# A change to a kernel

A Trainium2 kernel in raw Bass. Each change is traced through the code before it is run; then its result is given, and at the end why.

## The inputs

From the reference program:

~~~python
kernel_name = 'mk_macaron_d1_jaxref_r8_1c05da'
_drawn_inputs = setup_inputs
def setup_inputs(seed: int=0):
    np.random.seed(seed)
    _w = jnp.asarray
    def _L0_attn_setup():
        import jax, jax.numpy as jnp
        import numpy as np
        LR = 0.001
        def _mlp(params, h):
            W1, b1, W2, b2 = params
            return jax.nn.silu(h @ W1 + b1) @ W2 + b2
        key = jax.random.key(seed)
        ks = jax.random.split(key, 6)
        B, S, D = (8, 256, 128)
        sc = 1.0 / np.sqrt(D)
        x = jax.random.normal(ks[0], (B, S, D), dtype=jnp.float32)
        W_Q = jax.random.normal(ks[1], (D, D), dtype=jnp.float32) * sc
        W_KV = jax.random.normal(ks[2], (D, 2 * D), dtype=jnp.float32) * sc
        W1 = jax.random.normal(ks[3], (D, D), dtype=jnp.float32) * sc
        b1 = jnp.zeros((D,), dtype=jnp.float32)
        W2 = jax.random.normal(ks[4], (D, D), dtype=jnp.float32) * sc
        b2 = jnp.zeros((D,), dtype=jnp.float32)
        return {'x': x, 'W_Q': W_Q, 'W_KV': W_KV, 'W1': W1, 'b1': b1, 'W2': W2, 'b2': b2}
    _L0_attn_in = _L0_attn_setup()
    def _L0_ffn_setup():
        import jax, jax.numpy as jnp
        import numpy as np
        TOP_K = 2
        def _mlp(x, w_fc, w_proj):
            return jnp.square(jax.nn.relu(x @ w_fc.T)) @ w_proj.T
        key = jax.random.key(seed)
        ks = jax.random.split(key, 6)
        B, S, D, E = (4, 256, 128, 8)
        d_ff = 4 * D
        x = jax.random.normal(ks[0], (B, S, D), dtype=jnp.float32)
        router_w = jax.random.normal(ks[1], (E, D), dtype=jnp.float32) * 0.02
        w_fc = jax.random.normal(ks[2], (E, d_ff, D), dtype=jnp.float32) * 0.02
        w_proj = jax.random.normal(ks[3], (E, D, d_ff), dtype=jnp.float32) * 0.02
        shared_fc = jax.random.normal(ks[4], (d_ff, D), dtype=jnp.float32) * 0.02
        shared_proj = jax.random.normal(ks[5], (D, d_ff), dtype=jnp.float32) * 0.02
        return {'x': x, 'router_w': router_w, 'w_fc': w_fc, 'w_proj': w_proj, 'shared_fc': shared_fc, 'shared_proj': shared_proj}
    _L0_ffn_in = _L0_ffn_setup()
    _d = {'L0_attn_x': _L0_attn_in['x'], 'L0_attn_W_Q': _L0_attn_in['W_Q'], 'L0_attn_W_KV': _L0_attn_in['W_KV'], 'L0_attn_W1': _L0_attn_in['W1'], 'L0_attn_b1': _L0_attn_in['b1'], 'L0_attn_W2': _L0_attn_in['W2'], 'L0_attn_b2': _L0_attn_in['b2'], 'L0_ffn_router_w': _L0_ffn_in['router_w'], 'L0_ffn_w_fc': _L0_ffn_in['w_fc'], 'L0_ffn_w_proj': _L0_ffn_in['w_proj'], 'L0_ffn_shared_fc': _L0_ffn_in['shared_fc'], 'L0_ffn_shared_proj': _L0_ffn_in['shared_proj']}
    _x0 = _d['L0_attn_x']
    _d['L0_attn_x'] = jax.random.normal(jax.random.fold_in(jax.random.key(seed), 1), (2, 1024, 128), dtype=_x0.dtype)
    del _x0
    return _d
def setup_inputs(seed=0):
    import zlib
    import numpy as np
    out = dict(_drawn_inputs(seed))
    spreads = {'L0_attn_b1': (0.0, 0.1), 'L0_attn_b2': (0.0, 0.1)}
    factors = {'L0_attn_W_KV': 4.576,
     'L0_ffn_router_w': 3.979,
     'L0_ffn_w_fc': 3.785,
     'L0_ffn_w_proj': 3.454}
    for name, (base, spread) in spreads.items():
        noise = np.random.default_rng([zlib.crc32(name.encode()), seed]).standard_normal(out[name].shape)
        drawn = base * np.exp(spread * noise) if base else spread * noise
        out[name] = jnp.asarray(drawn.astype(out[name].dtype))
    for name, factor in factors.items():
        out[name] = (out[name] * factor).astype(out[name].dtype)
    return out
~~~

## The kernel

This version passes the check below. Parts that the changes do not touch are left out, as marked.

~~~python
from contextlib import ExitStack
import concourse.bass as bass
from concourse import mybir
ALU = mybir.AluOpType
ACT = mybir.ActivationFunctionType
AX = mybir.AxisListType
F32 = mybir.dt.float32
F32R = mybir.dt.float32r
I32 = mybir.dt.int32
U32 = mybir.dt.uint32
P = 128
B = 2
S = 1024
T = B * S
STEPS = P // B
NBLK = T // P
GRP = 4
NG = NBLK // GRP
COLS = GRP * P
E = 8
# ... lines 21 to 24 left out
PAIR = 2
NPAIR = NBLK // PAIR
PCOLS = PAIR * P
# ... lines 28 to 30 left out
ITERS = 7
PASSES = PAIR * ITERS
FIRST = 3
FILL = 5 * (PASSES - 4)
TOL = 3e-5
LR = 1e-3
GRAD = LR * 2.0 / (B * P)
EPS = 1e-5
def mk_macaron(nc, x, wq, wkv, w1, b1, w2, w2t, b2, router, experts, out):
    with ExitStack() as ctx:
        def sb(name, shape, dt=F32):
            return ctx.enter_context(nc.sbuf_tensor(name, shape, dt))
# ... lines 43 to 46 left out
        bank = [psum(f"bank{i}") for i in range(8)]
        res = sb("res", [P, NBLK, P])
        ln = sb("ln", [P, NBLK, P])
        ln_t = sb("ln_t", [P, T])
        w_hi = sb("w_hi", [P, E + 1, 2, FJ * P], F32R)
        w_lo = sb("w_lo", [P, E + 1, 2, FJ * P], F32R)
        stage = sb("stage", [P, (E + 1) * 2 * FJ * P])
        router_sb = sb("router_sb", [P, E])
        wq_sb = sb("wq_sb", [P, P])
        wkv_sb = sb("wkv_sb", [P, 2 * P])
        w1_sb = sb("w1_sb", [P, P])
        w2_sb = sb("w2_sb", [P, P])
        w2t_sb = sb("w2t_sb", [P, P])
        b1_sb = sb("b1_sb", [P, 1])
        b2_sb = sb("b2_sb", [P, 1])
        ident = sb("ident", [P, P])
# ... lines 63 to 65 left out
        ones = sb("ones", [P, 64])
        stats = sb("stats", [P, NBLK, 6])
# ... lines 68 to 77 left out
        topif = sb("topif", [P, NBLK, 8])
        pick = sb("pick", [P, NBLK, E])
        comb = sb("comb", [P, NBLK, E])
        root = sb("root", [P, NBLK, E + 1])
        ln1 = sb("ln1", [P, PAIR, P])
        k_new = sb("k_new", [P, PCOLS])
# ... lines 84 to 86 left out
        xs_full = sb("xs_full", [P, 2, PCOLS])
# ... lines 88 to 91 left out
        relu_p, sq_p, hi_p, lo_p = (v[:].rearrange("p b (a n) -> p (b a) n", n=PCOLS)
# ... lines 93 to 96 left out
        unused = sb("unused", [P, 1])
        k_t, v_t = stage[:, 0:T], stage[:, T:2 * T]
        k_rows = stage[:, 2 * T:3 * T].rearrange("p (b d) -> p b d", d=P)
        kk = stage[:, 3 * T:4 * T].rearrange("p (b d) -> p b d", d=P)
        krow_now = sb("krow_now", [P, P])
        v_now = sb("v_now", [P, P])
        sg = sb("sg", [P, P])
        a_t = sb("a_t", [P, P])
# ... lines 105 to 111 stand in the diff
        ee = sb("ee", [P, P])
        slope_u = sb("slope_u", [P, P])
        slope = sb("slope", [P, P])
        gap = sb("gap", [P, 2, P])
        gap_sq = sb("gap_sq", [P, 4, P])
        norms_now = sb("norms_now", [P, 4])
        norms = sb("norms", [P, 4])
# ... lines 119 to 150 left out
        res_done = sem("res_done")
# ... lines 152 to 161 left out
        p_outT_copied = sem("p_outT_copied")
# ... lines 163 to 167 left out
        kv_mm_done = sem("kv_mm_done")
        kk_mm_done = sem("kk_mm_done")
        kk_done = sem("kk_done")
        krows_copied = sem("krows_copied")
        kcol_done = sem("kcol_done")
        kcopy_done = sem("kcopy_done")
        vcol_done = sem("vcol_done")
        kT_done = sem("kT_done")
        know_done = sem("know_done")
        vnow_done = sem("vnow_done")
# ... lines 178 to 192 left out
        erows_done = sem("erows_done")
        half_done = sem("half_done")
        slope_done = sem("slope_done")
        da_done = sem("da_done")
        d_done = sem("d_done")
        upd_done = sem("upd_done")
        params_done = sem("params_done")
        gap_done = sem("gap_done")
        gap_step = sem("gap_step")
# ... lines 202 to 221 left out
        s_params = sem("s_params")
# ... lines 223 to 233 left out
        def col(block):
            return bass.ds(block * P, P)
# ... lines 236 to 244 left out
        def norm_stats(dve, at, g):
            for b in range(g * GRP, (g + 1) * GRP):
                last = nc.vector.bn_stats(stats[:, b, :], res[:, b, :])
# ... lines 248 to 250 left out
        def norm_moments(dve, at, g, stats_there):
            dve.wait_ge(dve_step, stats_there)
            for b in range(g * GRP, (g + 1) * GRP):
                last = nc.vector.bn_aggr(mv[:, b, :], stats[:, b, :])
# ... lines 255 to 263 left out
        def route(dve, at, f):
# ... lines 265 to 276 left out
            for b in range(NBLK):
                last = nc.vector.max(top[:, b, :], probs[:, b, :])
            dve_link(dve, last, at)
            for b in range(NBLK):
                last = nc.vector.max_index(topi[:, b, :], top[:, b, :], probs[:, b, :])
# ... lines 282 to 292 left out
            for k, dst in enumerate((comb, pick)):
                last = nc.vector.tensor_tensor(dst[:], iota_e[:], topif[:, :, k:k + 1].to_broadcast(n3), ALU.is_equal)
            dve_link(dve, last, at)
            for k, dst in enumerate((comb, pick)):
                last = nc.vector.tensor_tensor(dst[:], dst[:], root_top[:, :, k:k + 1].to_broadcast(n3), ALU.mult)
# ... lines 298 to 314 left out
        def pe_route(pe, f):
            for g in range(NG + 1):
                if g < NG:
# ... lines 318 to 321 left out
                    for b in range(GRP):
                        last = nc.tensor.transpose(bank[g % 2][:, b * P:(b + 1) * P], ln[:, g * GRP + b, :], ident[:])
                    last.then_inc(lnT_done, 1)
                if g:
                    pe.wait_ge(lnT_copied, f * NG + g)
                    for b in range((g - 1) * GRP, g * GRP):
                        last = nc.tensor.matmul(bank[6][:, b * E:(b + 1) * E], ln_t[:, b * P:(b + 1) * P],
                                                router_sb[:], start=True, stop=True)
            last.then_inc(logits_done, 1)
        def pe_ffn(pe):
            with pe.Fori(0, NG) as g:
                n0 = g * NHID
                def scaled_transposes(k):
                    pe.wait_ge(xs_done, g * (E + 1) + (k + 1))
                    for b in range(GRP):
                        last = nc.tensor.transpose(bank[4][:, b * P:(b + 1) * P], xs[:, k % 2, b, :], ident[:])
# ... lines 338 to 360 left out
        def pe_out_rows(pe, u, cols=out_t[:]):
            pe.wait_ge(outT_copied, u + 2)
            pe.wait_ge(res_done, u + 1)
            for b in range(GRP):
                last = nc.tensor.transpose(bank[5][:, b * P:(b + 1) * P], cols[:, b * P:(b + 1) * P], ident[:])
            last.then_inc(out_rows_done, 1)
        def act_ffn(act, f):
# ... lines 368 to 375 left out
            with act.Fori(0, NG) as g:
                n0 = g * NHID
                def transposed(k):
                    act.wait_ge(xsT_done, g * (E + 1) + (k + 1 + 2))
                    nc.scalar.copy(xs_hi[:, k % 2, :], bank[4][:]).then_inc(xsT_hi, 1)
# ... lines 381 to 400 left out
        def fill(s):
# ... lines 402 to 404 left out
            s, slots = s - FIRST, FILL - FIRST
            return order[len(order) * s // slots:len(order) * (s + 1) // slots] if 0 <= s < slots else []
        def hidden_of(slots):
            return [m for s in slots for kind, m in fill(s) if kind == "hid"]
# ... lines 409 to 416 stand in the diff
            for s in slots:
                if s == 0:
                    scaled_transposes(0)
                for kind, m in fill(s):
                    k, j = divmod(m, FJ)
                    if kind == "hid":
                        if j == 0:
                            pe.wait_ge(p_xsT_lo, n * (E + 1) + (k + 1))
# ... lines 425 to 430 stand in the diff
                        if j == 0 and k < E:
                            scaled_transposes(k + 1)
# ... lines 433 to 438 stand in the diff
                                     lo_p[:, m % PBUFS, :], m == 0, m == NHID - 1).then_inc(p_out_mm_done, 1)
        def act_fill(act, n, slots):
            def transposed(k):
                act.wait_ge(p_xsT_done, n * (E + 1) + (k + 1 + 2))
                nc.scalar.copy(xs_full[:, k % 2, :], bank[7][:, 0:PCOLS])
                nc.scalar.copy(xs_hi[:, k % 2, 0:PCOLS], bank[7][:, 0:PCOLS]).then_inc(p_xsT_hi, 1)
# ... lines 445 to 449 left out
            if 0 in slots:
                transposed(0)
            for m in hidden_of(slots):
# ... lines 453 to 455 left out
                nc.scalar.activation(relu_p[:, m % PBUFS, :], bank[4 + m % PBANKS][:, 0:PCOLS],
# ... lines 457 to 463 left out
        def dve_fill(dve, n, slots):
            for m in hidden_of(slots):
                dve.wait_ge(p_relu_done, n * NHID + (m + 1 + PBANKS))
                dve.wait_ge(p_lo_done, n * NHID + (m + 1))
                nc.vector.tensor_tensor(sq_p[:, m % PBUFS, :], relu_p[:, m % PBUFS, :], relu_p[:, m % PBUFS, :],
                                        ALU.mult).then_inc(p_sq_done, 1)
        def pool_pair(pool, n):
            def scale(k):
                pool.wait_ge(p_xsT_done, n * (E + 1) + (k + 1 + (k == 0)))
                nc.gpsimd.tensor_tensor(xs[:, k % 2, 0:PAIR], ln[:, bass.ds(n * PAIR, PAIR), :],
                                        root[:, bass.ds(n * PAIR, PAIR), k:k + 1].to_broadcast([P, PAIR, P]),
                                        ALU.mult).then_inc(p_xs_done, 1)
            def rest_of_transposed(k):
                pool.wait_ge(p_xsT_hi, n * (E + 1) + (k + 1))
                nc.gpsimd.tensor_tensor(xs_lo[:, k % 2, 0:PCOLS], xs_full[:, k % 2, :],
                                        xs_hi[:, k % 2, 0:PCOLS].bitcast(F32), ALU.subtract).then_inc(p_xsT_lo, 1)
# ... lines 480 to 484 left out
            for m in range(NHID):
# ... lines 486 to 488 left out
                elif j == 0 and k < E:
# ... lines 490 to 493 left out
                nc.gpsimd.tensor_tensor(lo_p[:, m % PBUFS, :], sq_p[:, m % PBUFS, :],
                                        hi_p[:, m % PBUFS, :].bitcast(F32), ALU.subtract).then_inc(p_lo_done, 1)
        def act_next(act, n, part):
            cols = bass.ds(n * PCOLS, PCOLS)
            if part == "out":
                act.wait_ge(p_out_mm_done, n * NHID + (NHID + PBUFS))
                nc.scalar.mul(out_t[:, 0:PCOLS], bank[6][:, 0:PCOLS], 0.5).then_inc(p_outT_copied, 1)
            elif part == "ln":
# ... lines 502 to 513 stand in the diff
                for b in range(PAIR):
                    last = nc.tensor.transpose(bank[7][:, b * P:(b + 1) * P], out_t[:, b * P:(b + 1) * P], ident[:])
                last.then_inc(p_out_rows_done, 1)
            elif part == "ln":
                pe.wait_ge(ln1_done, n + 1)
# ... lines 519 to 540 stand in the diff
            def link(ins):
                step[0] += 1
                ins.then_inc(p_norm_step, 1)
                dve.wait_ge(p_norm_step, n * NORM_STEPS + step[0])
            step = [at.get(part, 0)]
            if part == "res":
                dve.wait_ge(p_out_rows_done, n + 1)
                rows = res[:].rearrange("p b d -> p (b d)")[:, bass.ds(n * PCOLS, PCOLS)]
                link(nc.vector.tensor_tensor(rows, rows, bank[7][:, 0:PCOLS], ALU.add))
            elif part == "stats":
                for b in range(PAIR):
                    last = nc.vector.bn_stats(stats[:, b, :], res[:, bass.ds(n * PAIR + b, 1), :]
                                              .rearrange("p a d -> p (a d)"))
                link(last)
            elif part == "aggr":
                for b in range(PAIR):
                    last = nc.vector.bn_aggr(mv[:, b, :], stats[:, b, :])
                link(last)
            elif part == "seed":
                link(nc.vector.tensor_scalar(X, mv[:, 0:PAIR, 1], EPS, None, ALU.add))
                link(nc.vector.tensor_scalar(Z.bitcast(I32), X.bitcast(I32), 1, None, ALU.logical_shift_right))
                link(nc.vector.tensor_scalar(Y.bitcast(I32), Z.bitcast(I32), -1.0, float(0x5F3759DF),
                                             ALU.mult, ALU.add))
            elif part.startswith("newton"):
                link(nc.vector.tensor_tensor(Z, X, Y, ALU.mult))
                link(nc.vector.scalar_tensor_tensor(Z, Z, -0.5, Y, ALU.mult, ALU.mult))
                link(nc.vector.scalar_tensor_tensor(Y, Z, 1.5, Y, ALU.add, ALU.mult))
            elif part == "ln":
                for b in range(PAIR):
                    last = nc.vector.tensor_scalar(ln1[:, b, :], res[:, bass.ds(n * PAIR + b, 1), :]
                                                   .rearrange("p a d -> p (a d)"), mv[:, b, 0:1], rs_y[:, b:b + 1],
# ... lines 572 to 578 stand in the diff
                nc.vector.tensor_copy(k_t[:, bass.ds(n * PCOLS, PCOLS)], k_new[:]).then_inc(kcopy_done, 1)
            elif part == "kk":
                dve.wait_ge(kk_mm_done, n + 1)
                nc.vector.scalar_tensor_tensor(
                    kk[:, bass.ds(n * PAIR, PAIR), :], bank[4][:, 0:PCOLS].rearrange("p (b d) -> p b d", d=P), 1.0,
# ... lines 584 to 589 stand in the diff
        W = 2 * FJ * P
        block = ctx.enter_context(nc.Block())
        @block.sync
        def _(sp):
            for b in range(B):
                sp.dma_start(res[b * STEPS:(b + 1) * STEPS, :, :],
# ... lines 596 to 599 left out
            for dst, src in ((wkv_sb, wkv), (wq_sb, wq)):
# ... lines 601 to 606 left out
            sp.wait_ge(res_done, 2 * NG + 1)
            for b in range(B):
                sp.dma_start(out[b].rearrange("(c t) d -> t c d", t=STEPS),
                             res[b * STEPS:(b + 1) * STEPS, :, :]).then_inc(stored, 16)
            sp.wait_ge(stored, 16 * B)
        @block.gpsimd
        def _(pool):
            nc.gpsimd.memset(ident[:], 0.0)
            nc.gpsimd.memset(nmask[:], -1.0)
# ... lines 616 to 621 stand in the diff
            nc.gpsimd.iota(iota_e[:], pattern=[[0, NBLK], [1, E]], base=0, channel_multiplier=0,
                           allow_small_or_imprecise_dtypes=True)
            nc.gpsimd.affine_select(out=ident[:], in_=ident[:], compare_op=ALU.not_equal, fill=1.0, base=0,
                                    pattern=[[-1, P]], channel_multiplier=1).then_inc(consts_made, 1)
# ... lines 626 to 634 left out
            for k in range(E + 1):
                pool.wait_ge(w_hi_done, k + 1)
                nc.gpsimd.tensor_tensor(w_lo[:, k].rearrange("p a n -> p (a n)"), stage[:, k * W:(k + 1) * W],
                                        w_hi[:, k].rearrange("p a n -> p (a n)").bitcast(F32),
                                        ALU.subtract).then_inc(w_lo_done, 1)
            pool.wait_ge(root_done, 1)
            with pool.Fori(0, NPAIR) as n:
                pool_pair(pool, n)
            pool.wait_ge(root_done, 2)
            with pool.Fori(0, NG) as g:
                def scale(k):
                    pool.wait_ge(xsT_done, g * (E + 1) + (k + 1 + (k == 0)))
                    nc.gpsimd.tensor_tensor(xs[:, k % 2], ln[:, bass.ds(g * GRP, GRP), :],
                                            root[:, bass.ds(g * GRP, GRP), k:k + 1].to_broadcast([P, GRP, P]),
                                            ALU.mult).then_inc(xs_done, 1)
                for k in range(3):
                    scale(k)
                for m in range(1, NHID, 2):
# ... lines 653 to 655 left out
                    nc.gpsimd.tensor_tensor(hid_lo[:, m % BUFS, :], sq[:, m % BUFS, :],
                                            hid_hi[:, m % BUFS, :].bitcast(F32),
                                            ALU.subtract).then_inc(lo_odd_done, 1)
# ... lines 659 to 662 left out
        def _(act):
            act.sem_inc(relu_done, BUFS)
            act.sem_inc(outT_copied, 1)
            act.sem_inc(p_relu_done, PBANKS)
            act.sem_inc(p_outT_copied, 1)
            act.sem_inc(krows_copied, 1)
            for k in range(E + 1):
                act.wait_ge(w_in[k], 16)
                nc.scalar.copy(w_hi[:, k].rearrange("p a n -> p (a n)"),
# ... lines 672 to 678 stand in the diff
                        if point == "e" and u in range(T // PCOLS):
                            act.wait_ge(q_done, u + 1)
                            nc.scalar.copy(ln_t[:, u * PCOLS:(u + 1) * PCOLS],
                                           bank[4 + u % 2][:, 0:PCOLS]).then_inc(q_copied, 1)
                        return
                    act_fill(act, n, {"a": (5 * t,), "slope": (5 * t + 1,),
                                      "e": (5 * t + 2, 5 * t + 3, 5 * t + 4)}[point])
                    for part in {(PASSES - 4, "a"): ("out",), (PASSES - 1, "a"): ("ln",),
                                 (PASSES - 1, "slope"): ("k",)}.get((t, point), ()):
# ... lines 688 to 696 stand in the diff
                        act.wait_ge(h_done, n1)
                        nc.scalar.activation(a_t[:], bank[0][:, 0:P], ACT.Silu, bias=b1_sb[:]).then_inc(a_done, 1)
                        if i == 0:
                            act.wait_ge(half_done, c + 1)
                        nc.scalar.activation(th[:], bank[0][:, 0:P], ACT.Tanh, bias=b1_half[:],
                                             scale=0.5).then_inc(th_done, 1)
# ... lines 703 to 724 stand in the diff
            act.wait_ge(flag_done, 1)
            ok = act.value_load(flag[0:1, 0:1], min_val=0, max_val=1)
            with act.If(ok == 0):
                act.wait_ge(params_in, 16 * 12)
                with act.Fori(0, NBLK) as c:
                    act.wait_ge(s_upd, c * STEPS + 1)
                    nc.scalar.copy(krow_now[:], k_rows[:, bass.ds(c, 1), :].rearrange("p a d -> p (a d)"))\
                      .then_inc(s_know, 1)
                    with act.Fori(0, STEPS) as t:
                        n1 = c * STEPS + t + 1
                        act.wait_ge(s_h, n1)
                        nc.scalar.activation(sg[:], bank[0][:, 0:P], ACT.Sigmoid, bias=b1_sb[:]).then_inc(s_sg, 1)
                        act.wait_ge(s_aT, n1)
                        nc.scalar.copy(a_rows[:], bank[5][:, 0:P]).then_inc(s_arows, 1)
                        act.wait_ge(s_slopeT, n1)
                        nc.scalar.copy(slope_rows[:], bank[7][:, 0:P]).then_inc(s_sloperows, 1)
                act.wait_ge(s_params, 5 * S + 1)
            for g in range(NG):
                act.wait_ge(qh_done, g + 1)
                nc.scalar.activation(q_hid[g], bank[g][:], ACT.Silu, bias=b1_sb[:]).then_inc(qa_done, 1)
            for g in range(NG):
# ... lines 746 to 748 left out
                nc.scalar.activation(q_out[:, g % 2, :], bank[QY_BANK[g]][:], ACT.Identity,
                                     bias=b2_sb[:]).then_inc(outT_copied, 1)
            act_ffn(act, 1)
        @block.vector
        def _(dve):
# ... lines 754 to 765 stand in the diff
                        return
# ... lines 767 to 783 stand in the diff
                        side(t, "start")
                        dve.wait_ge(a_done, n1)
                        dve.wait_ge(th_done, n1)
                        nc.vector.scalar_tensor_tensor(slope_u[:], a_t[:], 1.0, th[:], ALU.subtract,
                                                       ALU.mult).then_inc(slope_step, 1)
                        dve.wait_ge(slope_step, n1)
                        nc.vector.scalar_tensor_tensor(slope[:], slope_u[:], 1.0, a_t[:], ALU.subtract,
                                                       ALU.subtract).then_inc(slope_done, 1)
                        side(t, "y")
                        if i == 0:
                            dve.wait_ge(vnow_done, c + 1)
                        dve.wait_ge(y_done, n1)
                        nc.vector.scalar_tensor_tensor(e_t[:], bank[1][:, 0:P], GRAD, v_now[:], ALU.mult,
                                                       ALU.subtract).then_inc(e_done, 1)
                        if i < ITERS - 1:
# ... lines 799 to 830 stand in the diff
                stats_there = norm_stats(dve, at, g)
            for g in range(NG):
                norm_moments(dve, at, g, stats_there)
# ... lines 834 to 853 stand in the diff
            with dve.If(ok == 0):
                dve.wait_ge(params_in, 16 * 12)
                with dve.Fori(0, NBLK) as c:
                    with dve.Fori(0, STEPS) as t:
                        n = c * STEPS + t
                        own = rowmask[:, bass.ds(t, 1)]
                        dve.wait_ge(s_params, 5 * n + 1)
                        nc.vector.tensor_scalar(v_now[:], v_t[:, col(c)], b2_sb[:], GRAD, ALU.subtract,
                                                ALU.mult).then_inc(s_step, 1)
                        dve.wait_ge(s_step, 3 * n + 1)
                        dve.wait_ge(s_sg, n + 1)
                        silu_rest(a_t[:], bank[0][:, 0:P], b1_sb[:], sg[:]).then_inc(s_a, 1)
                        dve.wait_ge(s_y, n + 1)
                        nc.vector.scalar_tensor_tensor(e_t[:], bank[1][:, 0:P], GRAD, v_now[:], ALU.mult,
                                                       ALU.subtract).then_inc(s_e, 1)
                        dve.wait_ge(s_a, n + 1)
                        nc.vector.scalar_tensor_tensor(slope_u[:], sg[:], 1.0, a_t[:], ALU.subtract,
                                                       ALU.mult).then_inc(s_step, 1)
                        dve.wait_ge(s_step, 3 * n + 2)
                        nc.vector.tensor_tensor(slope[:], sg[:], slope_u[:], ALU.subtract).then_inc(s_slope, 1)
                        dve.wait_ge(s_eT, n + 1)
                        nc.vector.tensor_scalar(ed_rows[:, 0, 0, :], bank[6][:, 0:P], own, None,
                                                ALU.mult).then_inc(s_ed, 1)
                        dve.wait_ge(s_da, n + 1)
                        dve.wait_ge(s_sloperows, n + 1)
                        nc.vector.tensor_tensor(ed_rows[:, 1, 1, :], bank[2][:, 0:P], slope_rows[:],
                                                ALU.mult).then_inc(s_step, 1)
                        dve.wait_ge(s_step, 3 * n + 3)
                        nc.vector.tensor_scalar(ed_rows[:, 0, 1, :], ed_rows[:, 1, 1, :], own, None,
                                                ALU.mult).then_inc(s_ed, 1)
# ... lines 884 to 896 left out
            with dve.Fori(0, NG) as g:
# ... lines 898 to 909 left out
                for m in range(NHID):
# ... lines 911 to 914 left out
                    nc.vector.tensor_tensor(sq[:, m % BUFS, :], relu[:, m % BUFS, :], relu[:, m % BUFS, :],
                                            ALU.mult).then_inc(sq_done, 1)
# ... lines 917 to 922 left out
        def _(pe):
            pe.sem_inc(out_mm_done, BUFS)
            pe.sem_inc(xsT_done, 2)
            for starts_at_1 in (out_rows_done, upd_done, s_upd):
                pe.sem_inc(starts_at_1, 1)
            pe.wait_ge(consts_made, 2 + B)
            pe.wait_ge(weights_in, 16)
            pe.sem_inc(p_out_mm_done, PBUFS)
            pe.sem_inc(p_xsT_done, 2)
            def queries(u):
                if u >= 2:
                    pe.wait_ge(q_copied, u - 1)
                nc.tensor.matmul(bank[4 + u % 2][:, 0:PCOLS], wq_sb[:], ln_t[:, u * PCOLS:(u + 1) * PCOLS],
                                 start=True, stop=True).then_inc(q_done, 1)
            def scan_pair(b, n):
                def side(t, *slots):
                    if n is None:
                        if slots[0] == 3 and t - 2 in range(T // PCOLS):
# ... lines 941 to 962 stand in the diff
                            pe.wait_ge(erows_done, c * ITERS + i)
# ... lines 964 to 969 stand in the diff
                            pe.wait_ge(th_done, n1)
                            mm(bank[0], a_t[:], a_t[:]).then_inc(aa_mm_done, 1)
                        side(t, 1)
                        pe.wait_ge(arows_done, n1)
                        pe.wait_ge(slope_done, n1)
                        nc.tensor.transpose(bank[3][:, P:2 * P], slope[:], ident[:]).then_inc(slopeT_done, 1)
                        if i:
                            mm(bank[2], ee[:], a_rows[:], stop=False)
                        side(t, 2)
                        pe.wait_ge(e_done, n1)
                        mm(bank[2], e_t[:], w2t_sb[:], start=(i == 0)).then_inc(da_done, 1)
                        if i < ITERS - 1:
                            mm(bank[1], e_t[:], e_t[:]).then_inc(ee_mm_done, 1)
                        pe.wait_ge(sloperows_done, n1)
# ... lines 984 to 1013 stand in the diff
            pe.wait_ge(flag_done, 1)
            ok = pe.value_load(flag[0:1, 0:1], min_val=0, max_val=1)
            with pe.If(ok == 0):
                pe.wait_ge(params_in, 16 * 12)
                with pe.Fori(0, NBLK) as c:
                    with pe.Fori(0, STEPS) as t:
                        pe.wait_ge(s_know, c + 1)
                        n = c * STEPS + t
                        pe.wait_ge(s_params, 5 * n + 1)
                        mm(bank[0], w1_sb[:], k_t[:, col(c)]).then_inc(s_h, 1)
                        pe.wait_ge(s_a, n + 1)
                        mm(bank[1], w2_sb[:], a_t[:]).then_inc(s_y, 1)
                        nc.tensor.transpose(bank[5][:, 0:P], a_t[:], ident[:]).then_inc(s_aT, 1)
                        pe.wait_ge(s_e, n + 1)
                        mm(bank[2], e_t[:], w2t_sb[:]).then_inc(s_da, 1)
                        nc.tensor.transpose(bank[6][:, 0:P], e_t[:], ident[:]).then_inc(s_eT, 1)
                        pe.wait_ge(s_slope, n + 1)
                        nc.tensor.transpose(bank[7][:, 0:P], slope[:], ident[:]).then_inc(s_slopeT, 1)
                        pe.wait_ge(s_arows, n + 1)
                        pe.wait_ge(s_ed, 2 * n + 2)
                        mm(bank[3], a_rows[:], ed_rows[:, 0, 0, :])
                        mm(bank[4], ed_rows[:, 0, 0, :], a_rows[:])
                        nc.tensor.matmul(bank[6][:, 0:1], ed_rows[:, 0, 0, :], ones[:, 0:1], start=True, stop=True)
                        mm(bank[0], krow_now[:], ed_rows[:, 0, 1, :])
                        nc.tensor.matmul(bank[5][:, 0:1], ed_rows[:, 0, 1, :], ones[:, 0:1], start=True,
                                         stop=True).then_inc(s_upd, 1)
                pe.wait_ge(s_params, 5 * S + 1)
            pe.wait_ge(q_copied, T // PCOLS)
# ... lines 1042 to 1080 left out
~~~

## The check

Each version is built for the chip and then run in the instruction-level simulator with its race detector on. The run must end, and the outputs must be finite and agree with the reference within bounds. A version can fail by a data race, a semaphore race, a deadlock, NaN or inf, wrong values, a read of memory that it has not written, or a refusal by the build. The simulator fills memory that was never written with NaN and refuses most reads of bytes that still belong to an earlier tile.

## Change 1, to the kernel above

~~~diff
--- before.py
+++ after.py
@@ -105,7 +105,7 @@
         a_rows = sb("a_rows", [P, P])
         aa = sb("aa", [P, P])
         e_t = sb("e_t", [P, P])
-        ed_rows = sb("ed_rows", [P, 2, 2, P])
+        ed_rows = sb("ed_rows", [P, 3, 2, P])
         th = sb("th", [P, P])
         slope_rows = sb("slope_rows", [P, P])
         b1_half = sb("b1_half", [P, 1])
@@ -409,8 +409,6 @@
         def pe_fill(pe, n, slots, first=False):
             def scaled_transposes(k):
                 pe.wait_ge(p_xs_done, n * (E + 1) + (k + 1))
-                if k == 0:
-                    pe.wait_ge(krows_copied, n + 1)
                 for b in range(PAIR):
                     last = nc.tensor.transpose(bank[7][:, b * P:(b + 1) * P], xs[:, k % 2, b, :], ident[:])
                 last.then_inc(p_xsT_done, 1)
@@ -425,6 +423,8 @@
                             if first:
                                 pe.wait_ge(w_hi_done, k + 1)
                                 pe.wait_ge(w_lo_done, k + 1)
+                            if m == 0 and not first:
+                                pe.wait_ge(kk_done, n)
                         pe.wait_ge(p_relu_done, n * NHID + (m + 1))
                         split_matmul(bank[4 + m % PBANKS][:, 0:PCOLS], *weight_parts(m, 0), xs_hi[:, k % 2, 0:PCOLS],
                                      xs_lo[:, k % 2, 0:PCOLS], True, True).then_inc(p_hid_mm_done, 1)
@@ -433,6 +433,7 @@
                     else:
                         if m == 0:
                             pe.wait_ge(p_outT_copied, n + 1)
+                            pe.wait_ge(krows_copied, n + 1)
                         pe.wait_ge(p_hi_done, n * NHID + (m + 1))
                         pe.wait_ge(p_lo_done, n * NHID + (m + 1 + PBUFS))
                         split_matmul(bank[6][:, 0:PCOLS], *weight_parts(m, 1), hi_p[:, m % PBUFS, :],
@@ -502,12 +503,11 @@
                 act.wait_ge(ln1T_done, n + 1)
                 nc.scalar.copy(ln_t[:, cols], bank[7][:, 0:PCOLS]).then_inc(ln1T_copied, 1)
             elif part == "k":
-                act.wait_ge(kv_mm_done, n + 1)
+                act.wait_ge(kv_mm_done, 2 * n + 1)
                 nc.scalar.copy(k_new[:], bank[4][:, 0:PCOLS]).then_inc(kcol_done, 1)
             elif part == "k_rows":
-                act.wait_ge(kT_done, n + 1)
                 nc.scalar.copy(k_rows[:, bass.ds(n * PAIR, PAIR), :].rearrange("p b d -> p (b d)"),
-                               bank[7][:, 0:PCOLS]).then_inc(krows_copied, 1)
+                               bank[6][:, 0:PCOLS]).then_inc(krows_copied, 1)
         def pe_next(pe, n, part):
             if part == "out":
                 pe.wait_ge(p_outT_copied, n + 2)
@@ -519,22 +519,23 @@
                 for b in range(PAIR):
                     last = nc.tensor.transpose(bank[7][:, b * P:(b + 1) * P], ln1[:, b, :], ident[:])
                 last.then_inc(ln1T_done, 1)
-            elif part == "kv":
+            elif part in ("k", "v"):
                 pe.wait_ge(ln1T_copied, n + 1)
-                for part in range(2):
-                    last = nc.tensor.matmul(bank[4 + part][:, 0:PCOLS], wkv_sb[:, part * P:(part + 1) * P],
-                                            ln_t[:, bass.ds(n * PCOLS, PCOLS)], start=True, stop=True)
-                last.then_inc(kv_mm_done, 1)
+                which = "kv".index(part)
+                nc.tensor.matmul(bank[4 + which][:, 0:PCOLS], wkv_sb[:, which * P:(which + 1) * P],
+                                 ln_t[:, bass.ds(n * PCOLS, PCOLS)], start=True, stop=True).then_inc(kv_mm_done, 1)
             elif part == "kk":
+                pe.wait_ge(p_outT_copied, n + 2)
                 pe.wait_ge(kcol_done, n + 1)
                 for b in range(PAIR):
-                    last = nc.tensor.transpose(bank[7][:, b * P:(b + 1) * P], k_new[:, b * P:(b + 1) * P], ident[:])
+                    last = nc.tensor.transpose(bank[6][:, b * P:(b + 1) * P], k_new[:, b * P:(b + 1) * P], ident[:])
                 last.then_inc(kT_done, 1)
                 for b in range(PAIR):
                     last = nc.tensor.matmul(bank[4][:, b * P:(b + 1) * P], k_new[:, b * P:(b + 1) * P],
                                             k_new[:, b * P:(b + 1) * P], start=True, stop=True)
                 last.then_inc(kk_mm_done, 1)
         NORM_STEPS = 15
+        PARAMS_AHEAD = 4
         def dve_next(dve, n, part):
             X, Y, Z = rs_x[:, 0:PAIR], rs_y[:, 0:PAIR], rs_t[:, 0:PAIR]
             at = {"res": 0, "stats": 1, "aggr": 2, "seed": 3, "newton0": 6, "newton1": 9, "newton2": 12}
@@ -572,7 +573,7 @@
                                                    ALU.subtract, ALU.mult)
                 last.then_inc(ln1_done, 1)
             elif part == "v":
-                dve.wait_ge(kv_mm_done, n + 1)
+                dve.wait_ge(kv_mm_done, 2 * n + 2)
                 nc.vector.tensor_copy(v_t[:, bass.ds(n * PCOLS, PCOLS)], bank[5][:, 0:PCOLS]).then_inc(vcol_done, 1)
             elif part == "k":
                 dve.wait_ge(kcol_done, n + 1)
@@ -584,6 +585,8 @@
                     nmask[:].rearrange("p b t -> p (b t)").unsqueeze(1).to_broadcast([P, PAIR, P]),
                     ALU.add, ALU.mult).then_inc(kk_done, 1)
         QY_BANK = (4, 6, 7, 0)
+        def buf(i):
+            return 2 if i == ITERS - 1 else i % 2
         def mm(out_bank, lhs_t, rhs, start=True, stop=True):
             return nc.tensor.matmul(out_bank[:, 0:P], lhs_t, rhs, start=start, stop=stop)
         mask = nmask[:].rearrange("p b t -> p (b t)")
@@ -616,6 +619,7 @@
             nc.gpsimd.memset(rowmask[:], 0.0)
             nc.gpsimd.memset(norms[:], 0.0)
             nc.gpsimd.memset(root[:], 1.0)
+            nc.gpsimd.memset(ed_rows[:], 0.0)
             pool.sem_inc(p_lo_done, PBUFS)
             nc.gpsimd.memset(ones[:], 1.0).then_inc(consts_made, 1)
             pool.wait_ge(consts_made, 1)
@@ -672,7 +676,6 @@
                                stage[:, k * W:(k + 1) * W]).then_inc(w_hi_done, 1)
             act_ffn(act, 0)
             def scan_pair(b, n):
-                act.wait_ge(krows_copied, b + 2)
                 def side(t, point):
                     if n is None:
                         u = t - 2
@@ -688,9 +691,6 @@
                         act_next(act, n, part)
                 for q in range(PAIR):
                     c = b * PAIR + q
-                    act.wait_ge(upd_done, 5 * c + 1)
-                    nc.scalar.copy(krow_now[:], k_rows[:, bass.ds(c, 1), :].rearrange("p a d -> p (a d)"))\
-                      .then_inc(know_done, 1)
                     for i in range(ITERS):
                         n1 = c * ITERS + (i + 1)
                         t = q * ITERS + i
@@ -703,22 +703,30 @@
                         side(t, "a")
                         act.wait_ge(aT_done, n1)
                         nc.scalar.copy(a_rows[:], bank[3][:, 0:P]).then_inc(arows_done, 1)
+                        if t == 0:
+                            act.wait_ge(kT_done, b + 1)
                         act.wait_ge(slopeT_done, n1)
                         nc.scalar.copy(slope_rows[:], bank[3][:, P:2 * P]).then_inc(sloperows_done, 1)
+                        if t == 0:
+                            act_next(act, b, "k_rows")
                         side(t, "slope")
+                        if i == 0:
+                            act.wait_ge(krows_copied, b + 2)
+                            act.wait_ge(upd_done, 5 * c + 1)
                         act.wait_ge(eT_done, n1)
-                        if i < 2:
-                            act.wait_ge(gap_done, c + 1)
-                        nc.scalar.copy(ed_rows[:, i % 2, 0, :], bank[3][:, 2 * P:3 * P]).then_inc(erows_done, 1)
+                        if i in (1, ITERS - 1):
+                            act.wait_ge(gap_step, 2 * c + 1 + (i > 1))
+                        nc.scalar.copy(ed_rows[:, buf(i), 0, :], bank[3][:, 2 * P:3 * P]).then_inc(erows_done, 1)
+                        if i == 0:
+                            nc.scalar.copy(krow_now[:], k_rows[:, bass.ds(c, 1), :].rearrange("p a d -> p (a d)"))\
+                              .then_inc(know_done, 1)
                         side(t, "e")
-                if n is not None:
-                    act_next(act, n, "k_rows")
             act_fill(act, 0, range(FILL))
-            for part in ("out", "ln", "k", "k_rows"):
+            for part in ("out", "ln", "k"):
                 act_next(act, 0, part)
-            act.wait_ge(krows_copied, 2)
             act.wait_ge(params_in, 16 * 7)
-            nc.scalar.activation(unused[:], k_rows[:, 0, 0:1], ACT.Silu)
+            act.wait_ge(kcol_done, 1)
+            nc.scalar.activation(unused[:], k_new[:, 0:1], ACT.Silu)
             with act.Fori(0, NPAIR - 1) as b:
                 scan_pair(b, b + 1)
             scan_pair(NPAIR - 1, None)
@@ -754,12 +762,36 @@
             at = [0]
             dve.sem_inc(sq_done, BUFS)
             dve.sem_inc(p_sq_done, PBUFS)
-            for starts_at_1 in (res_done, params_done, s_params, gap_done):
+            for starts_at_1 in (res_done, s_params):
                 dve.sem_inc(starts_at_1, 1)
+            dve.sem_inc(params_done, PARAMS_AHEAD)
             def update(params, signal):
                 for w, sums, count in params:
                     dve.wait_ge(upd_done if signal is params_done else s_upd, count)
                     nc.vector.tensor_tensor(w, w, sums, ALU.subtract).then_inc(signal, 1)
+            def half_bias(c):
+                dve.wait_ge(params_done, 5 * c + 1)
+                nc.vector.tensor_scalar(b1_half[:], b1_sb[:], 0.5, None, ALU.mult).then_inc(half_done, 1)
+            def targets(c):
+                dve.wait_ge(params_done, 5 * c + 3)
+                nc.vector.tensor_scalar(v_now[:], v_t[:, col(c)], b2_sb[:], GRAD, ALU.subtract,
+                                        ALU.mult).then_inc(vnow_done, 1)
+            def compare(u, parts):
+                new, old = ed_rows[:, buf(ITERS - 1)], ed_rows[:, buf(ITERS - 2)]
+                for part in parts:
+                    if part == 0:
+                        nc.vector.tensor_tensor(gap[:], new, old, ALU.subtract).then_inc(gap_step, 1)
+                    elif part < 5:
+                        k = part - 1
+                        x = (new[:, 0], new[:, 1], gap[:, 0, :], gap[:, 1, :])[k]
+                        dve.wait_ge(gap_step, 2 * u + 1)
+                        ins = nc.vector.tensor_tensor_reduce(gap_sq[:, k, :], x, x, 1.0, 0.0, ALU.mult, ALU.add,
+                                                             norms_now[:, k:k + 1])
+                        if part == 4:
+                            ins.then_inc(gap_step, 1)
+                    elif part == 5:
+                        dve.wait_ge(gap_step, 2 * u + 2)
+                        nc.vector.tensor_tensor(norms[:], norms[:], norms_now[:], ALU.add).then_inc(gap_done, 1)
             def scan_pair(b, n):
                 def side(t, point):
                     if n is None:
@@ -767,17 +799,13 @@
                     dve_fill(dve, n, {"start": (5 * t - 2, 5 * t - 1), "y": (), "d": (5 * t,),
                                       "ee": (5 * t + 1, 5 * t + 2)}[point])
                     for part in {(PASSES - 4, "ee"): ("res",), (PASSES - 3, "start"): ("stats",),
-                                 (PASSES - 3, "y"): ("aggr",), (PASSES - 3, "ee"): ("seed",),
-                                 (PASSES - 2, "start"): ("newton0",), (PASSES - 2, "y"): ("newton1",),
+                                 (PASSES - 3, "d"): ("aggr",), (PASSES - 3, "ee"): ("seed", "newton0"),
+                                 (PASSES - 2, "d"): ("newton1",),
                                  (PASSES - 2, "ee"): ("newton2", "ln"),
                                  (PASSES - 1, "ee"): ("v", "k")}.get((t, point), ()):
                         dve_next(dve, n, part)
                 for q in range(PAIR):
                     c = b * PAIR + q
-                    dve.wait_ge(params_done, 5 * c + 1)
-                    nc.vector.tensor_scalar(b1_half[:], b1_sb[:], 0.5, None, ALU.mult).then_inc(half_done, 1)
-                    nc.vector.tensor_scalar(v_now[:], v_t[:, col(c)], b2_sb[:], GRAD, ALU.subtract,
-                                            ALU.mult).then_inc(vnow_done, 1)
                     for i in range(ITERS):
                         n1 = c * ITERS + (i + 1)
                         t = q * ITERS + i
@@ -799,32 +827,32 @@
                             dve.wait_ge(aa_mm_done, c * (ITERS - 1) + (i + 1))
                             nc.vector.scalar_tensor_tensor(aa[:], bank[0][:, 0:P], 1.0, mask, ALU.add,
                                                            ALU.mult).then_inc(aa_done, 1)
+                        if t == 0:
+                            dve_next(dve, b, "kk")
                         side(t, "d")
                         dve.wait_ge(da_done, n1)
                         dve.wait_ge(sloperows_done, n1)
-                        nc.vector.scalar_tensor_tensor(ed_rows[:, i % 2, 1, :], bank[2][:, 0:P], -0.5, slope_rows[:],
+                        if i in (1, ITERS - 1):
+                            dve.wait_ge(gap_step, 2 * c + 1 + (i > 1))
+                        nc.vector.scalar_tensor_tensor(ed_rows[:, buf(i), 1, :], bank[2][:, 0:P], -0.5, slope_rows[:],
                                                        ALU.mult, ALU.mult).then_inc(d_done, 1)
                         if i < ITERS - 1:
                             dve.wait_ge(ee_mm_done, c * (ITERS - 1) + (i + 1))
                             nc.vector.tensor_tensor(ee[:], bank[1][:, 0:P], mask, ALU.mult).then_inc(ee_done, 1)
+                        if i < 6:
+                            compare(c, (i,))
                         side(t, "ee")
-                    update(((w2_sb[:], bank[3][:, 0:P], 5 * c + 3), (b2_sb[:], bank[3][:, P:P + 1], 5 * c + 3),
-                            (w2t_sb[:], bank[1][:, 0:P], 5 * c + 4), (w1_sb[:], bank[0][:, 0:P], 5 * c + 6),
-                            (b1_sb[:], bank[0][:, P:P + 1], 5 * c + 6)), params_done)
-                    new, old = ed_rows[:, (ITERS - 1) % 2], ed_rows[:, ITERS % 2]
-                    dve.wait_ge(erows_done, (c + 1) * ITERS)
-                    dve.wait_ge(d_done, (c + 1) * ITERS)
-                    dve.wait_ge(gap_done, c + 1)
-                    nc.vector.tensor_tensor(gap[:], new, old, ALU.subtract).then_inc(gap_step, 1)
-                    dve.wait_ge(gap_step, 2 * c + 1)
-                    for k, x in enumerate((new[:, 0], new[:, 1], gap[:, 0, :], gap[:, 1, :])):
-                        last = nc.vector.tensor_tensor_reduce(gap_sq[:, k, :], x, x, 1.0, 0.0, ALU.mult, ALU.add,
-                                                              norms_now[:, k:k + 1])
-                    last.then_inc(gap_step, 1)
-                    dve.wait_ge(gap_step, 2 * c + 2)
-                    nc.vector.tensor_tensor(norms[:], norms[:], norms_now[:], ALU.add).then_inc(gap_done, 1)
-                if n is not None:
-                    dve_next(dve, n, "kk")
+                    more = n is not None or q < PAIR - 1
+                    update(((w1_sb[:], bank[0][:, 0:P], 5 * c + 3), (b1_sb[:], bank[0][:, P:P + 1], 5 * c + 3),
+                            (w2_sb[:], bank[3][:, 0:P], 5 * c + 5), (b2_sb[:], bank[3][:, P:P + 1], 5 * c + 5)),
+                           params_done)
+                    if more:
+                        half_bias(c + 1)
+                    update(((w2t_sb[:], bank[1][:, 0:P], 5 * c + 6),), params_done)
+                    if more:
+                        if q == PAIR - 1:
+                            dve.wait_ge(vcol_done, n + 1)
+                        targets(c + 1)
             dve.wait_ge(x_in, 16 * B)
             dve.wait_ge(consts_made, 2 + B)
             for g in range(NG):
@@ -834,20 +862,22 @@
             normalise(dve, at)
             route(dve, at, 0)
             dve_fill(dve, 0, range(FILL))
-            for part in ("res", "stats", "aggr", "seed", "newton0", "newton1", "newton2", "ln", "v", "k", "kk"):
+            for part in ("res", "stats", "aggr", "seed", "newton0", "newton1", "newton2", "ln", "v", "k"):
                 dve_next(dve, 0, part)
             dve.wait_ge(vcol_done, 1)
             dve.wait_ge(params_in, 16 * 7)
+            half_bias(0)
+            targets(0)
             with dve.Fori(0, NPAIR - 1) as b:
                 scan_pair(b, b + 1)
-                dve.wait_ge(vcol_done, b + 2)
             scan_pair(NPAIR - 1, None)
+            compare(NBLK, range(6))
             dve.wait_ge(total_done, 1)
             dve_link(dve, nc.vector.tensor_copy(nrm[:], bank[7][0:1, 0:4]), at)
             dve_link(dve, nc.vector.scalar_tensor_tensor(good[:], nrm[:, 0:2], TOL * TOL, nrm[:, 2:4],
                                                          ALU.mult, ALU.is_ge), at)
             dve_link(dve, nc.vector.tensor_tensor(n_good[:], good[:, 0:1], good[:, 1:2], ALU.mult), at)
-            dve.wait_ge(params_done, 5 * NBLK + 1)
+            dve.wait_ge(params_done, 5 * NBLK + PARAMS_AHEAD)
             nc.vector.tensor_copy(flag[:], n_good[:]).then_inc(flag_done, 1)
             dve.wait_ge(flag_done, 1)
             ok = dve.value_load(flag[0:1, 0:1], min_val=0, max_val=1)
@@ -941,22 +971,26 @@
                             queries(t - 2)
                         return
                     pe_fill(pe, n, [5 * t + s for s in slots])
-                    for part in {(PASSES - 4, 2): ("out",), (PASSES - 1, 0): ("ln",), (PASSES - 1, 2): ("kv",),
-                                 (PASSES - 1, 3): ("kk",)}.get((t, slots[0]), ()):
+                    for part in {(PASSES - 4, 2): ("out",), (PASSES - 1, 0): ("ln",),
+                                 (PASSES - 1, 1): ("k",)}.get((t, slots[0]), ()):
                         pe_next(pe, n, part)
                 for q in range(PAIR):
                     c = b * PAIR + q
                     for i in range(ITERS):
                         n1 = c * ITERS + (i + 1)
                         t = q * ITERS + i
-                        new, old = i % 2, (i + 1) % 2
+                        old = buf(i - 1)
                         if i == 0:
                             pe.wait_ge(params_done, 5 * c + 1)
                             mm(bank[0], w1_sb[:], k_t[:, col(c)]).then_inc(h_done, 1)
+                            if q == 0:
+                                pe_next(pe, b, "kk")
                         else:
                             pe.wait_ge(aa_done, c * (ITERS - 1) + i)
                             mm(bank[0], w1_sb[:], k_t[:, col(c)], stop=False)
                             pe.wait_ge(d_done, c * ITERS + i)
+                            if t == 1:
+                                pe.wait_ge(kk_done, b + 1)
                             mm(bank[0], ed_rows[:, old, 1, :], kk[:, bass.ds(c, 1), :].rearrange("p a d -> p (a d)"),
                                start=False).then_inc(h_done, 1)
                             pe.wait_ge(ee_done, c * (ITERS - 1) + i)
@@ -964,6 +998,8 @@
                             mm(bank[1], ed_rows[:, old, 0, :], aa[:], stop=False)
                         side(t, 0)
                         pe.wait_ge(a_done, n1)
+                        if i == 0:
+                            pe.wait_ge(params_done, 5 * c + 4)
                         mm(bank[1], w2_sb[:], a_t[:], start=(i == 0)).then_inc(y_done, 1)
                         nc.tensor.transpose(bank[3][:, 0:P], a_t[:], ident[:]).then_inc(aT_done, 1)
                         if i < ITERS - 1:
@@ -984,30 +1020,30 @@
                         nc.tensor.transpose(bank[3][:, 2 * P:3 * P], e_t[:], ident[:]).then_inc(eT_done, 1)
                         if i < ITERS - 1:
                             side(t, 3, 4)
-                    e_last, d_last = (ed_rows[:, (ITERS - 1) % 2, k, :] for k in range(2))
+                    if n is not None and q == PAIR - 1:
+                        pe_next(pe, n, "v")
+                    e_last, d_last = (ed_rows[:, buf(ITERS - 1), k, :] for k in range(2))
+                    pe.wait_ge(know_done, c + 1)
+                    pe.wait_ge(d_done, (c + 1) * ITERS)
+                    mm(bank[0], krow_now[:], d_last).then_inc(upd_done, 1)
+                    nc.tensor.matmul(bank[0][:, P:P + 1], d_last, ones[:, 0:1], start=True, stop=True)\
+                      .then_inc(upd_done, 1)
                     pe.wait_ge(erows_done, (c + 1) * ITERS)
                     mm(bank[3], a_rows[:], e_last).then_inc(upd_done, 1)
                     nc.tensor.matmul(bank[3][:, P:P + 1], e_last, ones[:, 0:1], start=True, stop=True)\
                       .then_inc(upd_done, 1)
                     mm(bank[1], e_last, a_rows[:]).then_inc(upd_done, 1)
-                    pe.wait_ge(know_done, c + 1)
-                    pe.wait_ge(d_done, (c + 1) * ITERS)
-                    mm(bank[0], krow_now[:], d_last).then_inc(upd_done, 1)
-                    nc.tensor.matmul(bank[0][:, P:P + 1], d_last, ones[:, 0:1], start=True, stop=True)\
-                      .then_inc(upd_done, 1)
                     side(q * ITERS + ITERS - 1, 3, 4)
             pe_route(pe, 0)
             pe_fill(pe, 0, range(FILL), first=True)
             pe.wait_ge(params_in, 16 * 7)
-            for part in ("out", "ln", "kv", "kk"):
+            for part in ("out", "ln", "k", "v"):
                 pe_next(pe, 0, part)
             pe.wait_ge(params_in, 16 * 7)
             with pe.Fori(0, NPAIR - 1) as b:
                 pe.wait_ge(kcopy_done, b + 1)
-                pe.wait_ge(kk_done, b + 1)
                 scan_pair(b, b + 1)
             pe.wait_ge(kcopy_done, NPAIR)
-            pe.wait_ge(kk_done, NPAIR)
             scan_pair(NPAIR - 1, None)
             pe.wait_ge(gap_done, NBLK + 1)
             nc.tensor.matmul(bank[7][0:1, 0:4], ones[:, 0:1], norms[:], start=True, stop=True).then_inc(total_done, 1)
~~~

### Trace

1. The hunks in order.
- `ed_rows` gets 3 slots.
- `pe_fill`: `krows_copied` wait moves from the `bank[7]` transposes to the first `bank[6]` matmul; new `kk_done >= n` before the first hidden matmul.
- `act_next`: "k" waits `kv_mm_done >= 2n+1`; "k_rows" loses its `kT_done` wait and reads `bank[6]`.
- `pe_next`: "kv" splits into "k" (`bank[4]`) and "v" (`bank[5]`); "kk" transposes into `bank[6]`.
- `PARAMS_AHEAD = 4`; DVE "v" waits `2n+2`; `buf(i)` gives 0,1,0,1,0,1,2.
- Pool: `memset(ed_rows)`.
- ACT: `krow_now` copy moves into i=0; "k_rows" into t=0; `gap_step` waits.
- DVE: `half_bias`, `targets`, `compare`; "kk" at t=0; update order w1, b1, w2, b2, w2t.
- PE: "kk" at t=0, "v" after the last pass, new `params_done` wait, update matmuls reordered.

2. `params_done` equals 4 plus the finished updates. Chunk c raises it to 5c+5 (w1), 5c+6 (b1), 5c+7 (w2), 5c+8 (b2), 5c+9 (w2t). `half_bias(c+1)` waits 5c+6: b1 written. `targets(c+1)` waits 5c+8: b2 written. PE's h matmul of chunk c+1 waits 5c+6, its y matmul 5c+9, so `w2_sb`, `w2t_sb`, `bank[1]` and `bank[3]` are free. The final wait is 80+4 = 84, the total. Chunk 0 waits 1, 3 and 4, all met by the initial 4.

3. `upd_done` starts at 1. PE gives 5c+2 and 5c+3 (`bank[0]`), 5c+4 and 5c+5 (`bank[3]`), 5c+6 (`bank[1]`). DVE waits 5c+3, 5c+5, 5c+6, each after the update matmuls of the bank. ACT's `krow_now` copy in chunk c+1 waits 5c+6, past the read at 5c+2. These counts match.

4. `compare(c, (i,))` in chunk c tests chunk c-1's slots 2 and 1. `gap_step` reaches 2c+1 at i=0 (part 0) and 2c+2 at i=4. Slot 1 is rewritten at i=1 behind 2c+1; slot 2 at i=6 behind 2c+2, after parts 1 and 2 read it. `compare` runs for u = 0..16, so `gap_done` ends at 17 = `NBLK + 1`, PE's wait, without the removed initial increment. For u=0 the memset supplies zeros, ahead of `consts_made`, which DVE waits for.

5. Removed waits before `gap[:]`: `erows_done`, `d_done`, `gap_done`. Inside the loop the reads of `ed_rows` follow `upd_done` waits on matmuls issued after PE waited `erows_done` and `d_done`. For `compare(NBLK)` the last `update` waits `upd_done >= 81`, the same chain. The earlier readers of `gap` end at `gap_step` 2c, which part 5 waited for. Part 5 of u reads `norms_now` at i=5 and part 1 of u+1 rewrites it; between them DVE waits on `slope_step` and `params_done`, incremented by later DVE instructions. In the final call the `update` chain through PE (`d_done` at i=6) covers it. Closed.

6. `bank[6]` around "kk". Writers before: the out matmuls of pair b, read by ACT "out", which brings `p_outT_copied` to b+2; "kk" waits exactly that. ACT reads after `kT_done >= b+1`. The next out matmul, pair n=b+1, waits `krows_copied >= b+2`; the count is 1 plus copies, so b+2 follows pair b's copy. Pair 0's fill needs 1. Ordered both ways.

7. `bank[4]` around "kk". PE writes it after `kcol_done >= b+1`, ACT's read of K. DVE "kk" reads after `kk_mm_done`. The next hidden matmul (m=0, n=b+1) waits `kk_done >= b+1`. Is that a cycle? DVE "kk" at t=0 precedes `side(t, "d")` and follows `y_done`, `aa_mm_done` of t=0. `fill(s)` is empty for s below `FIRST` = 3, so m=0 comes no earlier than `side(0, 3, 4)`, after those matmuls. No cycle. For the last pair, `queries(0)` writes `bank[4]` at t=2, after the `kk_done` wait at t=1.

8. `bank[5]` and "v". PE "v" for n waits only `ln1T_copied`; earlier ACT relu reads precede that copy on ACT. `kv_mm_done` gives k=2n+1, v=2n+2. DVE "v" sits at (13, "ee") after the d write; PE issues "v" before waiting `d_done`, so no cycle. Is DVE's read ordered before the next hidden matmul into `bank[5]`? DVE's updates follow it, and PE waits `params_done` at the next chunk. In the prologue DVE waits `vcol_done >= 1`, then `half_done` and later `kk_done` gate PE. Covered.

9. `bank[7]` lost the `krows_copied` wait at `scaled_transposes(0)`. Its last reader in the previous pair is now ACT "ln" (`ln1T_copied`), which PE waited for in "k". DVE "res" precedes `ln1_done`. Safe.

10. `k_new`. ACT writes it for n at t=13; PE "kk" for b read it at t=0, far earlier and chained through later PE semaphores. DVE's `k_t` copy of pair b is ordered through `kcopy_done`, which PE waits at the loop head. The `unused` activation waits `kcol_done >= 1`.

11. `half_bias(c+1)` rewrites `b1_half`, read by ACT's Tanh at i=6; DVE waited `th_done` for it. `targets(c+1)` rewrites `v_now`, read by DVE's `e_t` at i=6, which precedes PE's updates through `e_done`. `half_done` and `vnow_done` still count c+1. `wait_ge(vcol_done, n + 1)` runs only when `more` and q=1, so n is not None.

12. `bank[0]` at the update. The matmul now comes first, behind `know_done` and `d_done`. ACT's reads of h at i=6 end with `th_done`; PE skips that wait at i=6, but waited `slope_done`, which follows `th_done` on DVE. `bank[3]` follows `erows_done`, the last ACT read. `bank[1]` follows `e_done`. `krow_now` reads `k_rows` behind `krows_copied >= b+2`, incremented by ACT's own copy earlier at t=0.

13. The h matmul of chunk c+1 waits only for w1 and b1 and writes `bank[0]` alone, while DVE reads banks 3 and 1. "kk" touches 6 and 4. `side(13, 3, 4)` covers slots 68, 69 and `side(0, 0)` transposes into `bank[7]`. No bank is shared. The aT transpose into `bank[3]` follows the 5c+4 wait.

14. Moved norm parts. "res", stats, aggr, seed, newton0, newton1, newton2, ln keep their order: (10,ee), (11,start), (11,d), (11,ee), (12,d), (12,ee). The step count stays 15. PE "k" at `side(13, 1)` needs ACT "ln" at (13,"a"), after PE "ln" at `side(13, 0)`; ACT "k" at (13,"slope") follows `slopeT_done`, issued before it. No cycle. ACT's `gap_step` wait at i=1 needs DVE part 0 at i=0, which depends only on i=0 work.

15. Space. `ed_rows` grows by 1024 bytes per partition; several allocations are left out, so no total can be formed. The new operands are SBUF for Pool and a single PSUM input for ACT and DVE.

16. No certain fault appears. The riskiest new access is the reuse of `bank[6]` for K rows, closed by `pe.wait_ge(p_outT_copied, n + 2)` and `pe.wait_ge(krows_copied, n + 1)`. The remaining risk is a same-engine ordering in `compare` or the `ed_rows` memset that the detector counts as open. The forecast is a pass.

Verdict before the run: it passes the check (chance of passing: 72 in 100).

### Result

The version passed the check.

## Why change 1 passed

A near version failed with a data race:

~~~text
RaceCondition: Single-core race (core 0)
READ(stage) without proper synchronization with prior op WRITE(stage) which is Activation instruction #115, but this READ is only synchronized with Activation instructions through #113.
Prior Instruction I-1069 : ACT TensorCopy out=[dt.float32@stage_set:R[Activation_tmp_1076][[9216, 128], [1, 256]]] in=[dt.float32@bank6_set:[[512, 128], [1, 256]]]  update:S[krows_copied]++1
Current Instruction I-1078 : ACT TensorCopy out=[dt.float32@krow_now_set:[[128, 128], [1, 128]]] in=[dt.float32@stage_set:R[Activation_tmp_1076][[9216, 128], [1, 128]]]  update:S[know_done]++1
~~~

From that version to this one:

~~~diff
--- before.py
+++ after.py
@@ -706,18 +706,19 @@
                         if t == 0:
                             act.wait_ge(kT_done, b + 1)
-                        if i == 0:
-                            act.wait_ge(upd_done, 5 * c + 1)
                         act.wait_ge(slopeT_done, n1)
                         nc.scalar.copy(slope_rows[:], bank[3][:, P:2 * P]).then_inc(sloperows_done, 1)
                         if t == 0:
                             act_next(act, b, "k_rows")
+                        side(t, "slope")
                         if i == 0:
-                            nc.scalar.copy(krow_now[:], k_rows[:, bass.ds(c, 1), :].rearrange("p a d -> p (a d)"))\
-                              .then_inc(know_done, 1)
-                        side(t, "slope")
+                            act.wait_ge(krows_copied, b + 2)
+                            act.wait_ge(upd_done, 5 * c + 1)
                         act.wait_ge(eT_done, n1)
                         if i in (1, ITERS - 1):
                             act.wait_ge(gap_step, 2 * c + 1 + (i > 1))
                         nc.scalar.copy(ed_rows[:, buf(i), 0, :], bank[3][:, 2 * P:3 * P]).then_inc(erows_done, 1)
+                        if i == 0:
+                            nc.scalar.copy(krow_now[:], k_rows[:, bass.ds(c, 1), :].rearrange("p a d -> p (a d)"))\
+                              .then_inc(know_done, 1)
                         side(t, "e")
             act_fill(act, 0, range(FILL))
~~~

The easiest place to break is the `krow_now` copy on ACT. It reads `k_rows`, a view of `stage`, and the change moved the "k_rows" copy out of `bank[6]` into the same pass, `t == 0`, on the same engine. The line that keeps it right is `act.wait_ge(krows_copied, b + 2)`. The semaphore starts at 1 and gains 1 per "k_rows" copy, so b+2 is met only once pair b's copy has completed.

The near version issued the `krow_now` copy directly behind `act_next(act, b, "k_rows")` without that wait. Its message names the pair: I-1069 writes `stage` from `bank6_set` and increments `krows_copied`; I-1078 reads `stage` into `krow_now_set`. The read was synchronized with Activation only through #113, and the write is #115. The message shows that queue order on ACT does not order a read after a write; a semaphore wait that covers the write does.

The kernel before the change had the same wait at the head of ACT's `scan_pair`; the diff removes it there, so it had to return behind the moved copy. The Trainium skill, page "VectorE: DVE Perf Modes", reports stale same-engine reads measured on trn2, a ScalarE accumulator output among them. This pair of copies on a chip: not run.

The trace in hindsight. The last sentence of step 12 decided it: the `krow_now` read sits behind `krows_copied >= b+2`. Step 16 ranked `bank[6]` riskiest instead. Step 13 holds: slots 68 and 69 lie above `FILL` = 50, so `fill` is empty there, and DVE's reads of `bank[0]` for w1 and b1 end before the next h matmul, which waits for `params_done` to reach 5c+6. Steps 7 and 13 rest on `fill`, partly left out; step 15 formed no total. The simulator pass settles the doubts on `compare`, the `ed_rows` memset and space for this check.

To carry over. When a change moves a copy that writes SBUF close ahead of its reader on the same engine, check that the wait on the writer's semaphore moved with it, stands after the write is issued, and counts that write.
